# A change to a kernel

A Trainium2 kernel in raw Bass. Each change is traced through the code before it is run; then its result is given, and at the end why.

## The inputs

From the reference program:

~~~python
kernel_name = 'mk_prb_d1_jaxref_r4_d58d8e'
_drawn_inputs = setup_inputs
def setup_inputs(seed: int=0):
    np.random.seed(seed)
    _w = jnp.asarray
    def _L0_attn_setup():
        import jax, jax.numpy as jnp
        import numpy as np
        D_MODEL = 256
        N_HEADS = 16
        D_HEAD = D_MODEL // N_HEADS
        SEQ = 1024
        BATCH = 1
        key = jax.random.key(seed)
        kx, kq, kk, kv, ko = jax.random.split(key, 5)
        scale = (1.0 / D_MODEL) ** 0.5
        return {'x': jax.random.normal(kx, (BATCH, SEQ, D_MODEL), dtype=jnp.float32), 'W_Q': jax.random.normal(kq, (D_MODEL, D_MODEL), dtype=jnp.float32) * scale, 'W_K': jax.random.normal(kk, (D_MODEL, D_MODEL), dtype=jnp.float32) * scale, 'W_V': jax.random.normal(kv, (D_MODEL, D_MODEL), dtype=jnp.float32) * scale, 'W_o': jax.random.normal(ko, (D_MODEL, D_MODEL), dtype=jnp.float32) * scale}
    _L0_attn_in = _L0_attn_setup()
    def _L0_ffn_setup():
        import jax, jax.numpy as jnp
        import numpy as np
        E = 16
        F_C = 2.0
        D = 256
        I = 4 * D
        IS = 2 * D
        B, S = (4, 256)
        key = jax.random.key(seed)
        ks = jax.random.split(key, 8)
        w = 0.02
        return {'hidden_states': jax.random.normal(ks[0], (B, S, D), dtype=jnp.float32), 'gate_w': jax.random.normal(ks[1], (E, D), dtype=jnp.float32) * w, 'Wg': jax.random.normal(ks[2], (E, I, D), dtype=jnp.float32) * w, 'Wu': jax.random.normal(ks[3], (E, I, D), dtype=jnp.float32) * w, 'Wd': jax.random.normal(ks[4], (E, D, I), dtype=jnp.float32) * w, 'Sg': jax.random.normal(ks[5], (IS, D), dtype=jnp.float32) * w, 'Su': jax.random.normal(ks[6], (IS, D), dtype=jnp.float32) * w, 'Sd': jax.random.normal(ks[7], (D, IS), dtype=jnp.float32) * w}
    _L0_ffn_in = _L0_ffn_setup()
    _d = {'L0_attn_x': _L0_attn_in['x'], 'L0_attn_W_Q': _L0_attn_in['W_Q'], 'L0_attn_W_K': _L0_attn_in['W_K'], 'L0_attn_W_V': _L0_attn_in['W_V'], 'L0_attn_W_o': _L0_attn_in['W_o'], 'L0_ffn_gate_w': _L0_ffn_in['gate_w'], 'L0_ffn_Wg': _L0_ffn_in['Wg'], 'L0_ffn_Wu': _L0_ffn_in['Wu'], 'L0_ffn_Wd': _L0_ffn_in['Wd'], 'L0_ffn_Sg': _L0_ffn_in['Sg'], 'L0_ffn_Su': _L0_ffn_in['Su'], 'L0_ffn_Sd': _L0_ffn_in['Sd']}
    _x0 = _d['L0_attn_x']
    _d['L0_attn_x'] = jax.random.normal(jax.random.fold_in(jax.random.key(seed), 1), (1, 4096, 256), dtype=_x0.dtype)
    del _x0
    return _d
def setup_inputs(seed=0):
    import zlib
    import numpy as np
    out = dict(_drawn_inputs(seed))
    spreads = {}
    factors = {'L0_ffn_gate_w': 8.0,
     'L0_ffn_Wg': 8.0,
     'L0_ffn_Wu': 8.0,
     'L0_ffn_Wd': 8.0,
     'L0_attn_W_Q': 8.0,
     'L0_attn_W_K': 8.0,
     'L0_attn_W_V': 8.0,
     'L0_attn_W_o': 8.0,
     'L0_ffn_Sg': 8.0,
     'L0_ffn_Su': 8.0,
     'L0_ffn_Sd': 8.0}
    for name, (base, spread) in spreads.items():
        noise = np.random.default_rng([zlib.crc32(name.encode()), seed]).standard_normal(out[name].shape)
        drawn = base * np.exp(spread * noise) if base else spread * noise
        out[name] = jnp.asarray(drawn.astype(out[name].dtype))
    for name, factor in factors.items():
        out[name] = (out[name] * factor).astype(out[name].dtype)
    return out
~~~

## The kernel

This version passes the check below. Parts that the changes do not touch are left out, as marked.

~~~python
import concourse.bass as bass
from concourse import mybir
from contextlib import ExitStack
F32 = mybir.dt.float32
BF16 = mybir.dt.bfloat16
I32 = mybir.dt.int32
U32 = mybir.dt.uint32
ACT = mybir.ActivationFunctionType
ALU = mybir.AluOpType
AX = mybir.AxisListType
P = 128
T = 4096
D = 256
DC = D // P
H = 16
DH = D // H
# ... lines 17 to 21 left out
GT = 512
NG = T // GT
TG = GT // P
VW = 32
HG = 4
NHG = H // HG
TERMS = [(0, 0), (0, 1), (1, 0), (1, 1), (0, 2), (2, 0)]
KR = len(TERMS) * DH
KM = KR + 3
# ... lines 31 to 33 left out
class Core:
    def __init__(self, nc, ctx):
        self.nc, self.ctx = nc, ctx
    def sb(self, name, shape, dt=F32):
        return self.ctx.enter_context(self.nc.sbuf_tensor(name, shape, dt))
    def bank(self, name, dt=F32, n=1):
        return self.ctx.enter_context(self.nc.psum_tensor(name, [P, 512 * n], dt))
    def sem(self, name):
        return self.ctx.enter_context(self.nc.semaphore(name))
class Chain:
    def __init__(self, eng, sem, per=0, i=0):
        self.eng, self.sem, self.n, self.first = eng, sem, 0, (i * per if per else 0)
        self.per = per
    def __call__(self, ins):
        self.n += 1
        ins.then_inc(self.sem, 1)
        self.eng.wait_ge(self.sem, self.first + self.n)
    def done(self):
        assert not self.per or self.n == self.per, self.n
def wait_alone(k, eng, sem, value):
    eng.wait_ge(sem, value)
    eng.sem_inc(k.s_alone[eng.engine], 1)
def constants(nc, k):
    k.identf = k.sb("identf", [P, P])
    k.identb = k.sb("identb", [P, P], BF16)
    k.before = k.sb("before", [P, P], BF16)
# ... lines 60 to 62 left out
    k.maskkq = k.sb("maskkq", [P, P], BF16)
    s = k.sem("s_const")
    with nc.Block() as block:
        @block.gpsimd
        def _(eng):
            fills = [(k.identf, 0.0), (k.identb, 0.0), (k.onesf, 1.0), (k.onesb, 1.0), (k.before, 1.0),
                     (k.maskqk, 0.0), (k.maskkq, 0.0)]
# ... lines 70 to 72 left out
            for buf, op, base, ch, st, fill in [
                (k.identf, ALU.not_equal, 0, 1, -1, 1.0),
                (k.identb, ALU.not_equal, 0, 1, -1, 1.0),
                (k.before, ALU.is_gt, 0, -1, 1, 0.0),
                (k.maskqk, ALU.is_ge, 0, 1, -1, NEG),
                (k.maskkq, ALU.is_ge, 0, -1, 1, NEG),
# ... lines 79 to 81 left out
def project(nc, k, x, wq, wk, wv, gate):
    ctx = ExitStack()
    c = Core(nc, ctx)
    with ctx:
        X = [c.sb(f"p_x{s}", [P, TG, D]) for s in range(2)]
        XN = [c.sb(f"p_xn{s}", [P, TG, D]) for s in range(2)]
        XS = [c.sb(f"p_xs{s}", [P, DC, GT]) for s in range(2)]
# ... lines 89 to 91 left out
        PTS = [c.sb(f"p_parts{s}", [P, 4, 3, GT], BF16) for s in range(2)]
        R = c.sb("p_rest", [P, 4, GT])
# ... lines 94 to 103 left out
        s_w = c.sem("p_w")
        s_x = [c.sem(f"p_sx{s}") for s in range(2)]
        s_ve, s_sd, s_xn, s_dve = (c.sem(f"p_{n}") for n in ("ve", "sd", "xn_", "dve"))
        s_tab = c.sem("p_tab")
        s_tr, s_xs, s_qk, s_v, s_vev = (c.sem(f"p_{n}") for n in ("tr", "xs", "qk", "v", "vev"))
        s_hi, s_r, s_mid, s_lo = (c.sem(f"p_{n}") for n in ("hi", "r", "mid", "lo"))
        s_xt = [c.sem(f"p_xt{s}") for s in range(2)]
        s_vst = [c.sem(f"p_vst{s}") for s in range(2)]
        s_pst = [c.sem(f"p_pst{s}") for s in range(2)]
        s_vp = c.sem("p_vp")
# ... lines 114 to 116 left out
        with nc.Block() as block:
            @block.sync
            def _(eng):
                for s in range(2):
                    eng.dma_start(X[s][:, :, :], xg[s]).then_inc(s_x[s], 16)
                for n, w in enumerate((wq, wk)):
# ... lines 123 to 127 left out
                def group(i, s, load):
# ... lines 129 to 135 left out
                    eng.dma_start(k.XT[:, :, bass.ds(g * GT, GT)], XS[s][:, :, :]).then_inc(s_xt[s], 16)
                    wait_alone(k, eng, s_vev, 4 * (g + 1) + 2)
                    eng.dma_start(vdg[g], VP[s][:, :, :, :].rearrange("p k h w -> p k (h w)")).then_inc(s_vst[s], 16)
                    for m in range(4):
                        wait_alone(k, eng, s_lo, 4 * g + m + 1 + 4)
                        eng.dma_start(k.qkd[m // 2, :, (m % 2) * P:(m % 2 + 1) * P, bass.ds(g * GT, GT)]
# ... lines 142 to 153 left out
            def _(eng):
# ... lines 155 to 220 left out
            def _(eng):
# ... lines 222 to 249 left out
            def _(eng):
# ... lines 251 to 261 left out
            def _(eng):
# ... lines 263 to 289 left out
def route(nc, k):
    ctx = ExitStack()
    c = Core(nc, ctx)
    with ctx:
# ... lines 294 to 328 left out
        s_d, s_lg, s_exp, s_cn, s_cp, s_bis = (c.sem(f"r_{n}") for n in ("d", "lg", "exp", "scn", "scp", "bis"))
        s_dq, s_io, s_msk, s_pre, s_oh, s_ohf, s_acc, s_idf, s_ids, s_fin, s_idx = (
            c.sem(f"r_{n}") for n in ("dq", "io", "msk", "pre", "oh", "ohf", "acc", "sidf", "ids", "fin", "idx"))
        s_one = c.sem("r_sone")
# ... lines 333 to 335 left out
        with nc.Block() as block:
            @block.gpsimd
            def _(eng):
# ... lines 339 to 346 left out
            def _(eng):
# ... lines 348 to 350 left out
            def _(eng):
# ... lines 352 to 358 left out
            def _(eng):
# ... lines 360 to 383 left out
                ch(eng.tensor_tensor(ABV[:, :, :], SC[:, :, :], th, ALU.is_gt))
                eng.tensor_tensor(EQU[:, :, :], SC[:, :, :], th, ALU.is_equal).then_inc(s_msk, 1)
                ch(eng.memset(RUN[:, :, :], 1.0))
                ch(eng.memset(RUN[:, :, 0:1], 0.0))
                eng.wait_ge(s_pre, 1)
                for S, tot, loc in ((SA, pA, pAb), (SE, pE, pEb)):
                    ch(eng.tensor_tensor_scan(flat(S), flat(RUN), tot[:, :], 0.0, ALU.mult, ALU.add))
                ch(eng.tensor_copy(CN[:, :], SA[:, :, NT - 1]))
                for S, tot, loc in ((SA, pA, pAb), (SE, pE, pEb)):
                    ch(eng.tensor_tensor(flat(S), flat(S), tot[:, :], ALU.subtract))
                    ch(eng.tensor_tensor(flat(S), flat(S), loc[:, :], ALU.add))
                ch(eng.tensor_tensor(SE[:, :, :], SE[:, :, :], bt(CN[:, :, None], [P, E, NT]), ALU.add))
                for S, M in ((SA, ABV), (SE, EQU)):
                    ch(eng.tensor_scalar(flat(S), flat(S), -float(T), None, ALU.add))
                    ch(eng.tensor_tensor(flat(S), flat(S), flat(M), ALU.mult))
                ch(eng.tensor_tensor(flat(SL), flat(SA), flat(SE), ALU.add))
                ch(eng.tensor_scalar(flat(SLI), flat(SL), float(T), None, ALU.add))
                ch(eng.tensor_scalar(flat(HII), flat(SLI), 5, None, ALU.logical_shift_right))
                ch(eng.tensor_copy(flat(HI), flat(HII)))
                ch(eng.tensor_scalar(flat(HII), flat(SLI), 31, None, ALU.bitwise_and))
                ch(eng.tensor_copy(flat(LO), flat(HII)))
                eng.wait_ge(s_io, 4)
                eng.sem_inc(s_ohf, 2)
                with eng.Fori(0, NT // 2) as i:
                    for s in range(2):
                        t = 2 * i + s
                        eng.wait_ge(s_ohf, t + 1)
                        eng.tensor_tensor(ONE[s][:, :, :], bt(IOTA[:, None, 0:16], [P, E, 16]),
                                          bt(HI[:, :, bass.ds(t, 1)], [P, E, 16]), ALU.is_equal).then_inc(s_one, 1)
                        eng.tensor_tensor(OLO[s][:, :, :], bt(IOTA[:, None, :], [P, E, 32]),
                                          bt(LO[:, :, bass.ds(t, 1)], [P, E, 32]), ALU.is_equal)
                        eng.wait_ge(s_one, t + 1)
                        eng.tensor_scalar(OHI[s][:, :, 0, :], ONE[s][:, :, :], PCOL[:, 0:1], None, ALU.mult)
                        eng.tensor_scalar(OHI[s][:, :, 1, :], ONE[s][:, :, :], TROW[:, bass.ds(t, 1)], None,
                                          ALU.mult).then_inc(s_oh, 1)
                eng.wait_ge(s_acc, 1)
                eng.tensor_copy(IDF[:, :], pI[0:32, :]).then_inc(s_idf, 1)
                eng.wait_ge(s_fin, 1)
                eng.tensor_copy(IDU[:, :], pF[0:16, :]).then_inc(s_ids, 1)
            @block.tensor
            def _(eng):
                with eng.Fori(0, 31) as i:
                    eng.wait_ge(s_cn, i + 1)
                    eng.matmul(pC[:, 0:E], k.onesf[:, :], CN[:, :], start=True, stop=True).then_inc(s_cp, 1)
                eng.wait_ge(s_msk, 2)
                for ps, w, m in ((pA, k.onesb, ABV), (pAb, k.before, ABV), (pE, k.onesb, EQU), (pEb, k.before, EQU)):
                    last = eng.matmul(ps[:, :], w[:, :], flat(m), start=True, stop=True)
                last.then_inc(s_pre, 1)
                eng.wait_ge(s_io, 4)
                eng.matmul(pI[0:32, :], ZB[:, 0:32], ZB[:, :], start=True, stop=False, skip_group_check=True)
                with eng.Fori(0, NT // 2) as i:
                    for s in range(2):
                        t = 2 * i + s
                        eng.wait_ge(s_oh, t + 1)
                        for e in range(E):
                            last = eng.matmul(pI[0:32, e * 32:(e + 1) * 32],
                                              OHI[s][:, e, :, :].rearrange("p a b -> p (a b)"),
                                              OLO[s][:, e, :], start=False, stop=False, skip_group_check=True)
                        last.then_inc(s_ohf, 1)
                eng.matmul(pI[0:32, :], ZB[:, 0:32], ZB[:, :], start=False, stop=True,
                           skip_group_check=True).then_inc(s_acc, 1)
                eng.wait_ge(s_idf, 1)
                for a in range(2):
                    last = eng.matmul(pF[0:16, :], k.identf[0:32, 16 * a:16 * a + 16], IDF[:, :],
                                      start=a == 0, stop=a == 1)
                last.then_inc(s_fin, 1)
def attend(nc, k):
    ctx = ExitStack()
    c = Core(nc, ctx)
    NQ = T // GT
    NB = TG
    NKB = T // P
    BLOCKS = [NB * (j + 1) for j in range(NQ)]
    BEFORE = [sum(BLOCKS[:j]) for j in range(NQ)]
    ALL = sum(BLOCKS)
    with ctx:
        KT = c.sb("a_k", [KM, HG, T], BF16)
        QT = [c.sb(f"a_q{n}", [KM, HG, GT], BF16) for n in range(4)]
        V = c.sb("a_v", [P, NKB, HG * VW])
        PR = [c.sb(f"a_p{n}", [P, HG, GT]) for n in range(2)]
# ... lines 464 to 470 stand in the diff
        pM = [c.bank(f"a_pm{n}") for n in range(3)]
        pS = [c.bank(f"a_ps{n}", n=2) for n in range(2)]
# ... lines 473 to 501 stand in the diff
        def fetch_q(eng, g, j):
            for n, (tq, _) in enumerate(TERMS):
                eng.dma_start(QT[j % 4][n * DH:(n + 1) * DH, :, :],
                              qv[0, tq, :, bass.ds(g * HG, HG), j * GT:(j + 1) * GT]).then_inc(s_q[j % 4], 16)
        def fetch_kv(eng, g, n):
            for m, (_, tk) in enumerate(TERMS):
                eng.dma_start(KT[m * DH:(m + 1) * DH, :, n * GT:(n + 1) * GT],
                              qv[1, tk, :, bass.ds(g * HG, HG), n * GT:(n + 1) * GT]).then_inc(s_kv[n], 16)
            eng.dma_start(V[:, n * NB:(n + 1) * NB, :],
                          vv[:, n * NB:(n + 1) * NB, bass.ds(g * HG * VW, HG * VW)]).then_inc(s_kv[n], 16)
        KV = 16 * (len(TERMS) + 1)
        QS = 16 * len(TERMS)
        def store_rows(eng, g, j):
# ... lines 515 to 524 stand in the diff
                for n in range(3):
# ... lines 526 to 533 stand in the diff
                    nxt = (g + 1) % NHG
                    for j in range(NQ):
                        wait_alone(k, eng, s_pv, g * ALL + BEFORE[j] + 2)
# ... lines 537 to 552 stand in the diff
                for n in range(3):
                    eng.wait_ge(s_q[n], QS * (1 + 2 * NHG))
# ... lines 555 to 567 stand in the diff
                        _, j, h, r, kc = u
                        w = GT if kc < j else (r + 1) * P
                        eng.tensor_reduce(MP[j % 2][:, h * NB + r, kc:kc + 1], ps[:, 0:w], AX.X,
# ... lines 571 to 583 stand in the diff
                        v = ps[:, :].rearrange("p (b h w) -> p b h w", b=NB, w=VW)
                        eng.wait_ge(s_as[j % 2], g * (16 * NQ // 2) + 16 * (j // 2) + 16)
                        eng.reciprocal(RD[j % 2][:, :, :], v[:, :, :, DH]).then_inc(s_rd, 1)
                        eng.wait_ge(s_rd, g * NQ + j + 1)
# ... lines 588 to 614 stand in the diff
                    n = 0
                    for j in range(NQ):
                        for b in range(NB * (j + 1)):
                            off = max(0, b - NB * j) * P
                            for a in range(2):
                                eng.wait_ge(s_st, g * 2 * ALL + 2 * n + a + 1)
                                eng.wait_ge(s_pv, g * ALL + n + 1)
                                eng.activation(PR[b % 2][:, 2 * a:2 * a + 2, off:GT],
                                               pS[a][:, :].rearrange("p (h n) -> p h n", h=2)[:, :, off:GT],
                                               ACT.Exp).then_inc(s_ex, 1)
                            n += 1
                        eng.wait_ge(s_pv, g * ALL + n + 2)
                        eng.copy(OT[j % 2][:, :], pO[:, :]).then_inc(s_ev, 1)
            @block.tensor
            def _(eng):
                def use(g, n, u):
                    ps = pM[n % 3]
                    if g is None:
# ... lines 633 to 638 stand in the diff
                        q = QT[j % 4][0:KR, h, r * P:(r + 1) * P]
                        last = eng.matmul(ps[:, 0:w], q, KT[0:KR, h, kc * GT:kc * GT + w], start=True, stop=kc < j)
# ... lines 641 to 647 stand in the diff
                        for r in range(NB):
# ... lines 649 to 655 stand in the diff
                eng.sem_inc(s_pv, 2)
# ... lines 657 to 680 stand in the diff
                        if b == 0:
                            eng.wait_ge(s_ev, g * NQ + j + 1)
                        for h in range(HG):
                            last = eng.matmul(pO[h * VW:(h + 1) * VW, off:GT], V[:, b, h * VW:(h + 1) * VW],
# ... lines 685 to 709 stand in the diff
        self.G = [c.sb(f"{name}_g{s}", [P, GT]) for s in range(2)]
        self.HT = [c.sb(f"{name}_h{s}", [P, IC, GT]) for s in range(2)]
        self.pG = [c.bank(f"{name}_pg{s}") for s in range(2)]
        self.pU = [c.bank(f"{name}_pu{s}") for s in range(2)]
        self.pO = [c.bank(f"{name}_po{s}") for s in range(2)]
        self.s_gu, self.s_gl, self.s_h, self.s_o, self.s_oe = (
            c.sem(f"{name}_{n}") for n in ("gu", "gl", "h", "o", "oe"))
    def act(self, eng, n):
        for ic in range(self.IC):
            eng.wait_ge(self.s_gu, n * self.IC + ic + 1)
            eng.wait_ge(self.s_h, n * self.IC + ic + 1)
            eng.activation(self.G[ic % 2][:, :], self.pG[ic % 2][:, :], ACT.Gelu).then_inc(self.s_gl, 1)
    def dve(self, eng, n, s):
        for ic in range(self.IC):
            eng.wait_ge(self.s_gl, n * self.IC + ic + 1)
            eng.tensor_tensor(self.HT[s][:, ic, :], self.G[ic % 2][:, :], self.pU[ic % 2][:, :],
                              ALU.mult).then_inc(self.s_h, 1)
    def up(self, eng, n, ic, wg, wu, rhs):
        eng.wait_ge(self.s_h, n * self.IC + ic + 1)
        for ps, w in ((self.pG, wg), (self.pU, wu)):
            for d in range(DC):
                last = eng.matmul(ps[ic % 2][:, :], w(d, ic), rhs(d), start=d == 0, stop=d == DC - 1)
        last.then_inc(self.s_gu, 1)
    def rows(self, eng, lhs, rhs, first=False, last=False):
        for t in range(TG):
            ins = eng.matmul(self.pO[t // 2][:, (t % 2) * D:(t % 2 + 1) * D], lhs(t), rhs,
                             start=first and t % 2 == 0, stop=last, skip_group_check=True)
        return ins
    def down(self, eng, n, s, ic, wd, first, last):
        eng.wait_ge(self.s_h, n * self.IC + ic + 1 + 2)
        ins = self.rows(eng, lambda t: self.HT[s][:, ic, t * P:(t + 1) * P], wd(ic), first, last)
        if last:
            ins.then_inc(self.s_o, 1)
def mix(nc, k, x, wo, sg, su, sd, out):
    ctx = ExitStack()
    c = Core(nc, ctx)
    IC = IS // P
    with ctx:
        net = Network(c, "m", IC)
        WG = c.sb("m_wg", [P, DC, IS])
        WU = c.sb("m_wu", [P, DC, IS])
        WD = c.sb("m_wd", [P, IC, D])
        WO = c.sb("m_wo", [P, DC, D])
        X = [c.sb(f"m_x{s}", [P, TG, D]) for s in range(2)]
        A = [c.sb(f"m_a{s}", [P, TG, D]) for s in range(2)]
        AT = [c.sb(f"m_at{s}", [P, DC, GT]) for s in range(2)]
        O = [c.sb(f"m_o{s}", [P, TG, D]) for s in range(2)]
        pT = [c.bank(f"m_pt{n}") for n in range(DC)]
        s_w = c.sem("m_w")
        s_in = [c.sem(f"m_in{s}") for s in range(2)]
        s_out = [c.sem(f"m_out{s}") for s in range(2)]
        s_t, s_at = (c.sem(f"m_{n}") for n in ("t", "sat"))
        xg = x.rearrange("a (g k p) d -> (a g) p k d", k=TG, p=P)
        og = out.rearrange("a (g k p) d -> (a g) p k d", k=TG, p=P)
        ag = k.attn.rearrange("(g k p) d -> g p k d", k=TG, p=P)
        with nc.Block() as block:
            @block.sync
            def _(eng):
                def fetch(g, s):
                    eng.dma_start(A[s][:, :, :], ag[g]).then_inc(s_in[s], 16)
                    eng.dma_start(X[s][:, :, :], xg[g]).then_inc(s_in[s], 16)
                fetch(0, 0)
                for buf, w in ((WG, sg), (WU, su), (WD, sd), (WO, wo)):
                    eng.dma_start(buf[:, :, :], w.rearrange("(c p) n -> p c n", p=P)).then_inc(s_w, 16)
                fetch(1, 1)
                for s in range(2):
                    eng.sem_inc(s_out[s], 16)
                def store(i, s):
                    wait_alone(k, eng, net.s_oe, TG * (2 * i + s + 1) + TG)
                    eng.dma_start(og[2 * i + s], O[s][:, :, :]).then_inc(s_out[s], 16)
                with eng.Fori(0, NG // 2 - 1) as i:
                    for s in range(2):
                        store(i, s)
                        fetch(2 * i + s + 2, s)
                for s in range(2):
                    store(NG // 2 - 1, s)
                    eng.wait_ge(s_out[s], 16 * (NG // 2 + 1))
            @block.scalar
            def _(eng):
                with eng.Fori(0, NG // 2) as i:
# ... lines 790 to 796 left out
            def _(eng):
# ... lines 798 to 809 left out
            def _(eng):
# ... lines 811 to 814 left out
                with eng.Fori(0, NG // 2) as i:
                    for s in range(2):
                        g = 2 * i + s
                        rhs = lambda d: k.XT[:, d, bass.ds(g * GT, GT)]
# ... lines 819 to 831 left out
                        for d in range(DC):
                            net.rows(eng, lambda t: AT[s][:, d, t * P:(t + 1) * P], WO[:, d, :], first=d == 0)
# ... lines 834 to 837 left out
def experts(nc, k, wg, wu, wd, out):
# ... lines 839 to 841 left out
    with ctx:
# ... lines 843 to 847 left out
        XT = [c.sb(f"e_xt{s}", [P, DC, GT]) for s in range(2)]
# ... lines 849 to 853 left out
        s_w = [c.sem(f"e_sw{s}") for s in range(2)]
        s_ig = [c.sem(f"e_sig{s}") for s in range(2)]
        s_iy = [c.sem(f"e_siy{s}") for s in range(2)]
        s_g = [c.sem(f"e_sg{s}") for s in range(2)]
        s_t, s_xt, s_w4, s_sc, s_add = (c.sem(f"e_{n}") for n in ("t", "sxt", "w4", "sc", "add"))
        iv = k.idx.rearrange("e (p t) -> e p t", t=TG)
        rows = out.rearrange("a t d -> (a t) d")
# ... lines 861 to 863 left out
        with nc.Block() as block:
            @block.sync
            def _(eng):
# ... lines 867 to 869 left out
                def tokens(bufs, sem, e, s):
                    eng.dma_start(bufs[s][:, :], iv[e]).then_inc(sem[s], 16)
# ... lines 872 to 890 left out
            def _(eng):
# ... lines 892 to 899 left out
                with eng.Fori(0, E // 2) as i:
                    for s in range(2):
# ... lines 902 to 907 left out
                        for t in range(TG):
                            eng.indirect_dma_start(out=rows, out_offset=bass.IndirectOffsetOnAxis(
# ... lines 910 to 916 left out
            def _(eng):
# ... lines 918 to 928 left out
            def _(eng):
# ... lines 930 to 944 left out
            def _(eng):
# ... lines 946 to 975 left out
def program(nc, x, wq, wk, wv, wo, gate, wg, wu, wd, sg, su, sd, out):
    with ExitStack() as ctx:
# ... lines 978 to 984 left out
        k.SC = k.sb("scores", [P, E, NT])
        k.s_alone = {e: k.sem(f"alone_{n}") for n, e in (("dve", nc.vector.engine), ("pool", nc.gpsimd.engine), ("sp", nc.sync.engine))}
# ... lines 987 to 992 left out
def kernel(**inputs):
# ... lines 994 to 996 left out
    def turned(name):
        return np.ascontiguousarray(np.swapaxes(np.asarray(inputs[name]), -1, -2))
    laid = {
# ... lines 1000 to 1004 left out
        "gate": turned("L0_ffn_gate_w"),
        "wg": turned("L0_ffn_Wg"),
        "wu": turned("L0_ffn_Wu"),
        "wd": turned("L0_ffn_Wd"),
        "sg": turned("L0_ffn_Sg"),
        "su": turned("L0_ffn_Su"),
        "sd": turned("L0_ffn_Sd"),
# ... lines 1012 to 1019 left out
~~~

## The check

Each version is built for the chip and then run in the instruction-level simulator with its race detector on. The run must end, and the outputs must be finite and agree with the reference within bounds. A version can fail by a data race, a semaphore race, a deadlock, NaN or inf, wrong values, a read of memory that it has not written, or a refusal by the build. The simulator fills memory that was never written with NaN and refuses most reads of bytes that still belong to an earlier tile. The race detector takes semaphore waits and drains, with what follows from them, as order. Queue order serves between TensorE's matmuls and transposes, except in the row-tile case below; on another engine it does not order a compute instruction's write after an earlier compute instruction's read, whatever the distance. It also counts as data races, when nothing orders them, two engines on one PSUM bank and 32-partition quadrant, reads included; two matmuls from different row tiles of one tiling mode into one bank and quadrant; and two Pool instructions in which different Q7 cores both read or both write the same 16 partitions, the cores being counted from each operand's start partition. A wait on an engine's compute instruction covers its earlier compute instructions. Most reads of SBUF or PSUM bytes last written under another tensor's name are refused, padding included.

## Change 1, to the kernel above

~~~diff
--- before.py
+++ after.py
@@ -464,7 +464,7 @@
         MP = [c.sb(f"a_mp{n}", [P, HG * NB, NQ]) for n in range(2)]
         NM = [c.sb(f"a_nm{n}", [P, HG * NB]) for n in range(2)]
         R1 = c.sb("a_r1", [HG * NB, P])
-        NB3 = [c.sb(f"a_nb{n}", [HG * NB, 3, P], BF16) for n in range(2)]
+        NB3 = [c.sb(f"a_nb{n}", [HG * NB, 3, P], BF16) for n in range(4)]
         OT = [c.sb(f"a_ot{n}", [P, GT]) for n in range(2)]
         RD = [c.sb(f"a_rd{n}", [P, NB, HG]) for n in range(2)]
         AN = [c.sb(f"a_an{n}", [P, NB, HG * DH]) for n in range(2)]
@@ -473,29 +473,42 @@
         pO = c.bank("a_po")
         s_kv = [c.sem(f"a_kv{n}") for n in range(NQ)]
         s_q = [c.sem(f"a_sq{n}") for n in range(4)]
-        s_one, s_mb, s_mf, s_nm, s_sp, s_nb, s_nq = (c.sem(f"a_{n}") for n in ("one", "mb", "mf", "snm", "sp", "snb", "nq"))
+        s_one, s_mb, s_mf, s_nm, s_sp, s_nb = (c.sem(f"a_{n}") for n in ("one", "mb", "mf", "snm", "sp", "snb"))
+        s_nq = [c.sem(f"a_nq{n}") for n in range(4)]
         s_st, s_ex, s_pv, s_ev, s_rd = (c.sem(f"a_{n}") for n in ("st", "ex", "pv", "ev", "srd"))
         s_as = [c.sem(f"a_as{n}") for n in range(2)]
         def units(j):
             return [(h, r, kc) for kc in range(j + 1) for h in range(HG) for r in range(NB)]
-        def place(j):
-            jn = (j + 1) % NQ
-            n = NB * (j + 1)
-            lists = [[] for _ in range(n)]
-            todo = [("unit", jn) + u for u in units(jn)]
-            a, b = (0, n - 2) if jn else (12, n - 6)
-            for m, u in enumerate(todo):
-                lists[a + m * (b - a) // len(todo)].append(u)
-            if j:
-                lists[1].insert(0, ("out", j - 1))
-            lists[n - 1 if jn else b].append(("max", jn))
+        AHEAD = 3
+        START = 8
+        RATE, LAST_RATE = 4.6, 5.0
+        SPAN = 5
+        UNITS = {t: [("unit", t) + u for u in units(t)] for t in range(NQ)}
+        def plan():
+            lists = [[] for _ in range(ALL)]
+            at, room = ALL, 0.0
+            for t in [*range(AHEAD - 1, -1, -1), *range(NQ - 1, AHEAD - 1, -1)]:
+                due, rate = (ALL - 2, LAST_RATE) if t < AHEAD else (BEFORE[t] - SPAN, RATE)
+                if at > due:
+                    at, room = due, rate
+                lists[at + 1].append(("max", t))
+                for u in reversed(UNITS[t]):
+                    while room < 1 and at > 0:
+                        at, room = at - 1, room + rate
+                    room -= 1
+                    lists[at].insert(0, u)
+            for t in range(NQ - 1):
+                lists[BEFORE[t + 1] + 1].insert(0, ("out", t))
+            assert all(u[1] >= AHEAD for ls in lists[:BEFORE[-1] + START] for u in ls if u[0] == "unit")
             return lists
-        PLAN = [place(j) for j in range(NQ)]
+        PLAN = plan()
         TAIL = [("out", NQ - 1)]
-        USES = [u for j in range(NQ) for ls in PLAN[j] for u in ls] + TAIL
+        USES = [u for ls in PLAN for u in ls] + TAIL
         PER = len(USES)
-        FIRST = [("unit", 0) + u for u in units(0)] + [("max", 0)]
+        FIRST = [u for t in range(AHEAD) for u in UNITS[t] + [("max", t)]]
         F = len(FIRST)
+        def turned(g, t):
+            return t if g is None else g * NQ + (t if t >= AHEAD else NQ + t)
         qv = k.qkd.rearrange("a t (h d) n -> a t d h n", d=DH)
         vv = k.vd.rearrange("(b p) w -> p b w", p=P)
         av = k.attn.rearrange("(b p) w -> p b w", p=P)
@@ -515,10 +528,14 @@
             wait_alone(k, eng, s_mf, g * PER + F + USES.index(("out", j)) + 1 + 3)
             eng.dma_start(av[:, j * NB:(j + 1) * NB, bass.ds(g * HG * DH, HG * DH)],
                           AN[j % 2][:, :, :]).then_inc(s_as[j % 2], 16)
-        def store_max(eng, b):
+        def store_max(eng, g, t):
+            if g is None:
+                eng.wait_ge(s_nb, t + 1)
+            else:
+                wait_alone(k, eng, s_nb, turned(g, t) + 1)
             for n in range(3):
-                eng.dma_start(QT[b[1] % 4][KR + n:KR + n + 1, :, :].rearrange("o h n -> o (h n)"),
-                              NB3[b[1] % 2][:, n, :]).then_inc(s_nq, 16)
+                eng.dma_start(QT[t % 4][KR + n:KR + n + 1, :, :].rearrange("o h n -> o (h n)"),
+                              NB3[t % 4][:, n, :]).then_inc(s_nq[t % 4], 16)
         with nc.Block() as block:
             @block.sync
             def _(eng):
@@ -526,8 +543,8 @@
                     fetch_q(eng, 0, n)
                 for n in range(NQ):
                     fetch_kv(eng, 0, n)
-                eng.wait_ge(s_nb, 1)
-                store_max(eng, (0, 0))
+                for t in range(AHEAD):
+                    store_max(eng, None, t)
                 for n in range(2):
                     eng.sem_inc(s_as[n], 16)
                 with eng.Fori(0, NHG) as g:
@@ -537,16 +554,16 @@
                         fetch_q(eng, g if j + 3 < NQ else nxt, (j + 3) % NQ)
                         if j:
                             store_rows(eng, g, j - 1)
+                        if AHEAD <= j + 1 < NQ:
+                            store_max(eng, g, j + 1)
                         if j < NQ - 1:
-                            wait_alone(k, eng, s_nb, g * NQ + j + 2)
-                            store_max(eng, (0, j + 1))
                             continue
                         for n in range(NQ):
-                            if n == 6:
-                                wait_alone(k, eng, s_nb, g * NQ + NQ + 1)
-                                store_max(eng, (0, 0))
+                            if n in (4, 6):
+                                store_max(eng, g, (n - 4) // 2)
                             wait_alone(k, eng, s_pv, g * ALL + BEFORE[j] + NB * (n + 1) + 2)
                             fetch_kv(eng, nxt, n)
+                        store_max(eng, g, AHEAD - 1)
                         store_rows(eng, g, j)
                 for n in range(2):
                     eng.wait_ge(s_as[n], 16 * (NQ // 2 * NHG + 1))
@@ -555,13 +572,14 @@
                 eng.wait_ge(s_q[3], QS * 2 * NHG)
                 for n in range(NQ):
                     eng.wait_ge(s_kv[n], KV * (NHG + 1))
-                eng.wait_ge(s_nq, 48 * (NQ * NHG + 1))
+                for n in range(4):
+                    eng.wait_ge(s_nq[n], 48 * (2 * NHG + (n < AHEAD)))
             @block.gpsimd
             def _(eng):
                 eng.memset(KT[KR:KM, :, :], 1.0).then_inc(s_one, 1)
             @block.vector
             def _(eng):
-                def use(g, n, u, step):
+                def use(g, n, u):
                     ps = pM[n % 3]
                     eng.wait_ge(s_mb, (g * PER + F if g is not None else 0) + n + 1)
                     if u[0] == "unit":
@@ -571,13 +589,13 @@
                                           ALU.max).then_inc(s_mf, 1)
                     elif u[0] == "max":
                         j = u[1]
-                        nb = NB3[j % 2]
+                        nb = NB3[j % 4]
                         eng.tensor_copy(nb[:, 0, :], ps[0:HG * NB, 0:P]).then_inc(s_sp, 1)
-                        eng.wait_ge(s_sp, 2 * step + 1)
+                        eng.wait_ge(s_sp, 2 * turned(g, j) + 1)
                         eng.tensor_tensor(R1[:, :], ps[0:HG * NB, 0:P], nb[:, 0, :], ALU.subtract).then_inc(s_mf, 1)
                         eng.wait_ge(s_mf, (g * PER + F if g is not None else 0) + n + 1 + 3)
                         eng.tensor_copy(nb[:, 1, :], R1[:, :]).then_inc(s_sp, 1)
-                        eng.wait_ge(s_sp, 2 * step + 2)
+                        eng.wait_ge(s_sp, 2 * turned(g, j) + 2)
                         eng.tensor_tensor(nb[:, 2, :], R1[:, :], nb[:, 1, :], ALU.subtract).then_inc(s_nb, 1)
                     else:
                         j = u[1]
@@ -588,27 +606,19 @@
                         eng.tensor_tensor(AN[j % 2][:, :, :].rearrange("p b (h d) -> p b h d", h=HG), v[:, :, :, 0:DH],
                                           RD[j % 2][:, :, :, None].to_broadcast([P, NB, HG, DH]),
                                           ALU.mult).then_inc(s_mf, 1)
-                def rows(g, n, u, step):
+                def rows(g, n, u):
                     if u[0] == "unit" and u[1:] == (u[1],) + units(u[1])[-1]:
                         j = u[1]
                         eng.wait_ge(s_mf, (g * PER + F if g is not None else 0) + n + 1 + 3)
                         eng.tensor_reduce(NM[j % 2][:, :], MP[j % 2][:, :, 0:j + 1], AX.X, ALU.max,
                                           negate=True).then_inc(s_nm, 1)
                 for n, u in enumerate(FIRST):
-                    use(None, n, u, 0)
-                    rows(None, n, u, 0)
+                    use(None, n, u)
+                    rows(None, n, u)
                 with eng.Fori(0, NHG) as g:
-                    n = 0
-                    for j in range(NQ):
-                        for ls in PLAN[j]:
-                            for u in ls:
-                                step = g * NQ + j + 1
-                                use(g, n, u, step)
-                                rows(g, n, u, step)
-                                n += 1
-                    for u in TAIL:
-                        use(g, n, u, 0)
-                        n += 1
+                    for n, u in enumerate(USES):
+                        use(g, n, u)
+                        rows(g, n, u)
             @block.scalar
             def _(eng):
                 with eng.Fori(0, NHG) as g:
@@ -633,6 +643,8 @@
                         eng.wait_ge(s_mf, n + 1)
                     else:
                         eng.wait_ge(s_mf, g * PER + F + (n + 1 if n > 2 else n + 3))
+                    if u == UNITS.get(u[1], [None])[0]:
+                        operands(0 if g is None else g + (u[1] < AHEAD), u[1])
                     if u[0] == "unit":
                         _, j, h, r, kc = u
                         w = GT if kc < j else (r + 1) * P
@@ -641,7 +653,7 @@
                         if kc == j:
                             last = eng.matmul(ps[:, w - P:w], k.identb[:, :], k.maskqk[:, :], start=False, stop=True)
                     elif u[0] == "max":
-                        eng.wait_ge(s_nm, g * NQ + (u[1] or NQ) + 1 if g is not None else 1)
+                        eng.wait_ge(s_nm, turned(g, u[1]) + 1)
                         last = eng.transpose(ps[0:HG * NB, 0:P], NM[u[1] % 2][:, :], k.identf[:, :])
                     else:
                         eng.wait_ge(s_ev, g * NQ + u[1] + 2)
@@ -649,7 +661,7 @@
                             last = eng.transpose(ps[:, r * P:(r + 1) * P], OT[u[1] % 2][:, r * P:(r + 1) * P],
                                                  k.identf[:, :])
                     last.then_inc(s_mb, 1)
-                def operands(g, j, extra=0):
+                def operands(g, j):
                     eng.wait_ge(s_q[j % 4], QS * (2 * g + j // 4 + 1))
                     eng.wait_ge(s_kv[j], KV * (g + 1))
                 eng.sem_inc(s_mf, 3)
@@ -657,24 +669,22 @@
                 eng.sem_inc(s_ex, 2)
                 eng.sem_inc(s_ev, 1)
                 eng.wait_ge(s_one, 1)
-                operands(0, 0)
                 for n, u in enumerate(FIRST):
                     use(None, n, u)
                 with eng.Fori(0, NHG) as g:
-                    n = 0
+                    n = [0]
                     blk = 0
-                    def scores(j, b, blk):
+                    def scores(j, b, blk, a):
                         off = max(0, b - NB * j) * P
-                        for a in range(2):
-                            eng.wait_ge(s_ex, g * 2 * ALL + 2 * blk + a - 2 + 1 + 2)
-                            for h in (2 * a, 2 * a + 1):
-                                col = (h % 2) * GT
-                                last = eng.matmul(pS[a][:, col + off:col + GT], KT[0:KM, h, b * P:(b + 1) * P],
-                                                  QT[j % 4][0:KM, h, off:GT], start=True, stop=b < NB * j)
-                                if b >= NB * j:
-                                    last = eng.matmul(pS[a][:, col + off:col + off + P], k.identb[:, :],
-                                                      k.maskkq[:, :], start=False, stop=True)
-                            last.then_inc(s_st, 1)
+                        eng.wait_ge(s_ex, g * 2 * ALL + 2 * blk + a - 2 + 1 + 2)
+                        for h in (2 * a, 2 * a + 1):
+                            col = (h % 2) * GT
+                            last = eng.matmul(pS[a][:, col + off:col + GT], KT[0:KM, h, b * P:(b + 1) * P],
+                                              QT[j % 4][0:KM, h, off:GT], start=True, stop=b < NB * j)
+                            if b >= NB * j:
+                                last = eng.matmul(pS[a][:, col + off:col + off + P], k.identb[:, :],
+                                                  k.maskkq[:, :], start=False, stop=True)
+                        last.then_inc(s_st, 1)
                     def product(j, b, blk):
                         off = max(0, b - NB * j) * P
                         eng.wait_ge(s_ex, g * 2 * ALL + 2 * blk + 2 + 2)
@@ -685,25 +695,25 @@
                                               PR[b % 2][:, h, off:GT], start=b == 0, stop=b == NB * j + NB - 1,
                                               skip_group_check=True)
                         last.then_inc(s_pv, 1)
+                    def beside(us):
+                        for u in us:
+                            use(g, n[0], u)
+                            n[0] += 1
                     for j in range(NQ):
-                        eng.wait_ge(s_nq, 48 * (g * NQ + j + 1))
-                        nb = NB * (j + 1)
-                        for b in range(nb):
-                            scores(j, b, blk + b)
-                            if b == 0 and j < NQ - 1:
-                                operands(g, j + 1)
-                            if j == NQ - 1 and b == 12:
-                                operands(g + 1, 0)
+                        eng.wait_ge(s_nq[j % 4], 48 * (2 * g + j // 4 + 1))
+                        for b in range(BLOCKS[j]):
+                            us = PLAN[blk]
+                            q = (len(us) + 2) // 4
+                            scores(j, b, blk, 0)
+                            beside(us[:q])
+                            scores(j, b, blk, 1)
+                            beside(us[q:2 * q])
                             if b:
-                                product(j, b - 1, blk + b - 1)
-                            for u in PLAN[j][b]:
-                                use(g, n, u)
-                                n += 1
-                        product(j, nb - 1, blk + nb - 1)
-                        blk += nb
-                    for u in TAIL:
-                        use(g, n, u)
-                        n += 1
+                                product(j, b - 1, blk - 1)
+                            beside(us[2 * q:])
+                            blk += 1
+                        product(j, b, blk - 1)
+                    beside(TAIL)
 class Network:
     def __init__(self, c, name, IC):
         self.IC = IC
~~~

### Trace

1. The hunks, in order.
- `NB3` grows from 2 to 4 buffers of [16, 3, 128] bf16.
- `s_nq` becomes four semaphores. `place(j)` gives way to one `plan()` over 144 blocks. `FIRST` now holds turns 0 to 2, and `turned` numbers the turns.
- `store_max(g, t)` waits on `s_nb` itself and uses `QT[t % 4]`, `NB3[t % 4]` and `s_nq[t % 4]`.
- Sync: three initial stores; in the loop, stores at `j + 1`, at n = 4 and 6, and after the KV loop; the final waits follow.
- Vector: `step` becomes `turned(g, j)` in the `s_sp` counts, `nb = NB3[j % 4]`, and one flat loop over `USES`.
- Tensor: `operands` moves into `use`, the `s_nm` count uses `turned`, `scores` is split by `a`, and `beside` interleaves the uses.

2. Constants: NQ = 8, NB = 4, NHG = 4, BEFORE = 0, 4, 12, 24, 40, 60, 84, 112, ALL = 144. Turn t has 16(t+1) units. `plan` walks t = 2, 1, 0, 7, 6, 5, 4, 3 backward.
- t=2: due 142, 48 units at 5 a block, blocks 142 down to 133, 2 room left; max in 143.
- t=1: max in `lists[134]`; 2 units in 133, then down to 127.
- t=0: max in 128; blocks 126 to 123.
- t=7: due 107; 128 units reach block 80; max in 108.
- t=6: due 79; blocks 79 to 55; max in 80.
- t=5: blocks 55 to 34; max in 56.
- t=4: blocks 34 to 17; max in 35.
- t=3: blocks 17 to 3; max in 18.
No index leaves 0..143, and all units find room. The assert covers lists before 112 + 8 = 120; turn 0 starts at 123, so it holds. Each max stands after its last unit and before its scores: 18 < 24, 35 < 40, 56 < 60, 80 < 84, 108 < 112.

3. Do the counters follow that order? The maxima run 0, 1, 2, then 3..7, 0, 1, 2 per group. `turned` gives 0, 1, 2, then 8g+3..8g+7, 8g+8, 8g+9, 8g+10. That is the order of the increments of `s_nm` and `s_nb`, and of the pairs on `s_sp`. `eng.wait_ge(s_nm, turned(g, u[1]) + 1)` therefore names the right reduction, and the `s_sp` waits 2·turned+1 and +2 name its own copies. F = 99; `s_mf` and `s_mb` still advance by one a use.

4. Do turn-ahead units see their operands? `operands(0 if g is None else g + (u[1] < AHEAD), u[1])` runs at each turn's first unit. For t=0 at block 123 it waits `s_q[0]` for 2(g+1)+1 fetches and `s_kv[0]` for g+2. Sync fetched Q 0 at j=5, and fetches KV 0 after 4 products of j=7 (block 115). t=1 at block 127 needs KV 1, fetched after 8 products; t=2 at 133 needs KV 2, after 12. All three fetches stand before `if n in (4, 6)` can stop sync. t=3 at block 3 needs Q 3, fetched at j=0, whose wait asks only for earlier groups' products. t=4 at 17, 5 at 34, 6 at 55 and 7 at 80 find fetches gated on 4, 12, 24 and 40 products. Lower chunks were awaited by earlier turns, so no wait here points forward.

5. Can a fetch overwrite operands still in use? QT[0] for the next turn 0 is refilled once j=4's products are done; their `s_pv` also covers the earlier scores. KT chunk n is refilled after products through block 4n+3 of j=7, while turn 7's units ended by 107. Ahead units read chunks 0 to 2 in their new contents only. QT rows 96 to 98 are rewritten at j=2..6 for turn j+1, whose buffer last served turn j-3; the j=7 stores reuse turns 4, 5 and 6. All those scores are covered by the `s_pv` wait sync has passed.

6. `NB3[t % 4]`: does a copy of turn t+4 meet the DMA of turn t? The DVE max waits `s_mb`; before that PE passed `eng.wait_ge(s_nq[j % 4], 48 * (2 * g + j // 4 + 1))` for turn t. For instance max 4 in 35 follows PE's wait for turn 0, max 7 in 108 follows that for turn 3 at 24, and next max 0 in 128 follows that for turn 4. The next group's max 3 follows the wait for turn 7. The counts agree: `s_nq[0]` gets 48 initially, 96 with turn 4, 144 with next turn 0; `s_nq[3]` gets 48, 96. The final values are 48·9 for n < 3 and 48·8 for n = 3. New increments begin only after `s_pv` carries the older PE wait, which closes the shared-semaphore question.

7. `MP` and `NM` have two slots, and a DVE write is not ordered after an earlier DVE read by the queue. Turn 2's first `MP[0]` write is far past turn 0's reduction: 32 units of turn 1 lie between. PE's wait on `s_mf` for use n-3 precedes the `s_mb` that DVE awaits, and completing that later DVE instruction covers the reduction. The same chain covers R1. `NM[t % 2]` is rewritten after DVE has waited past the PE transpose of max t-2; every max precedes the last unit of turn t+1. RAW inside a max keeps its `s_sp` and `s_mf` waits.

8. Could sync, DVE and PE wait in a ring? At j=2 sync waits for out 1 (block 13), then max 3 (block 18), then 24 products; no PE step up to block 24 needs more from sync than Q 3, 4 and 5, already issued. The pattern repeats through j=6. At j=7 it waits for out 6 (block 113), KV 0..3, max 0 (128), 20 products, KV 4, 24 products, KV 5, max 1 (134), and so on, then max 2 (143) and the tail. PE needs none of KV 4..7 before the next group. Out j on DVE needs the rows store of j-2, whose sync iteration j-1 waits only on earlier blocks. Out 1 of the next group needs store 7, behind TAIL only.

9. Does the new interleave stall the Scalar engine? `scores(…, a)` for block blk waits for the activation of blk-1 on `pS[a]`. That activation needs products through blk-3, and PE issued product blk-2 in the preceding block. `product(j, b - 1, blk - 1)` has the correct number because `blk` is raised later; after the loop `product(j, b, blk - 1)` is the last block. Out t runs in block b=1 of turn t+1, after the copy can start, and the b=0 product waits `s_ev`.

10. PSUM: `pM[n % 3]` is reused under the unchanged `s_mf` waits, with the first three uses of a group waiting for all before them. Uses between the `scores` halves lie in other banks, so no open group in `pS` or `pO` loses bits. The Trainium skill (PSUM) says that a first matmul clears only its own bank and quadrants. Matmul shapes are unchanged, so row tiles do not alter.

11. Space and names: NB3 adds 1,536 bytes a partition, small; three semaphores are added. `operands` is defined before `FIRST` is traced. For a max or out tuple the comparison with a unit tuple is false, so no stray wait arises. QT rows for turns 0 to 2 are written by `store_max(eng, None, t)` before their scores' `s_nq` wait.

12. No fault was found. The riskiest new access is the early refill and read of KT for the next group's units; `eng.wait_ge(s_kv[j], KV * (g + 1))` inside `operands`, with the `s_pv` gate in sync, closes it. The forecast is a pass; lines left out keep a small doubt.

Verdict before the run: it passes the check (chance of passing: 88 in 100).

### Result

The version passed the check.

## Why change 1 passed

A near version failed with a data race:

~~~text
RaceCondition: Single-core race (core 0)
WRITE(a_nb0) without proper synchronization with prior op READ(a_nb0) that updates a_nq0 to 16, but this WRITE only waited on a_nq0 >= 0. The prior op is SDMA packets on HWDGE queue of SP (qSPDynamicHW) engines 0,1,2,3,4,5,6,7,8,9,10,11,12,13,14,15 (#144 on engine 0).
Prior Instruction I-1324 :  SP DMACopy wait:S[a_snb]>=1 out=[dt.bfloat16@a_q0_set+196608:[[2048, 1], [128, 16], [1, 128]]] in=[dt.bfloat16@a_nb0_set:[[384, 16], [1, 1], [1, 128]]] queue=qSPDynamicHW mode=Copy oob_is_err=True cce_op=AluOpType.bypass single_packet=False ant_dge_precooked=False  update:S[a_nq0]+=16
[cut]
~~~

From that version to this one (the hunks that bear on the fault; one other is left out):

~~~diff
--- before.py
+++ after.py
@@ -465,5 +465,5 @@
         NM = [c.sb(f"a_nm{n}", [P, HG * NB]) for n in range(2)]
         R1 = c.sb("a_r1", [HG * NB, P])
-        NB3 = [c.sb(f"a_nb{n}", [HG * NB, 3, P], BF16) for n in range(2)]
+        NB3 = [c.sb(f"a_nb{n}", [HG * NB, 3, P], BF16) for n in range(4)]
         OT = [c.sb(f"a_ot{n}", [P, GT]) for n in range(2)]
         RD = [c.sb(f"a_rd{n}", [P, NB, HG]) for n in range(2)]
@@ -475,5 +475,5 @@
         s_q = [c.sem(f"a_sq{n}") for n in range(4)]
         s_one, s_mb, s_mf, s_nm, s_sp, s_nb = (c.sem(f"a_{n}") for n in ("one", "mb", "mf", "snm", "sp", "snb"))
-        s_nq = [c.sem(f"a_nq{n}") for n in range(2)]
+        s_nq = [c.sem(f"a_nq{n}") for n in range(4)]
         s_st, s_ex, s_pv, s_ev, s_rd = (c.sem(f"a_{n}") for n in ("st", "ex", "pv", "ev", "srd"))
         s_as = [c.sem(f"a_as{n}") for n in range(2)]
@@ -536,5 +536,5 @@
             for n in range(3):
                 eng.dma_start(QT[t % 4][KR + n:KR + n + 1, :, :].rearrange("o h n -> o (h n)"),
-                              NB3[t % 2][:, n, :]).then_inc(s_nq[t % 2], 16)
+                              NB3[t % 4][:, n, :]).then_inc(s_nq[t % 4], 16)
         with nc.Block() as block:
             @block.sync
@@ -590,5 +590,5 @@
                     elif u[0] == "max":
                         j = u[1]
-                        nb = NB3[j % 2]
+                        nb = NB3[j % 4]
                         eng.tensor_copy(nb[:, 0, :], ps[0:HG * NB, 0:P]).then_inc(s_sp, 1)
                         eng.wait_ge(s_sp, 2 * turned(g, j) + 1)
@@ -701,5 +701,5 @@
                             n[0] += 1
                     for j in range(NQ):
-                        eng.wait_ge(s_nq[j % 2], 48 * (g * (NQ // 2) + j // 2 + 1))
+                        eng.wait_ge(s_nq[j % 4], 48 * (2 * g + j // 4 + 1))
                         for b in range(BLOCKS[j]):
                             us = PLAN[blk]
~~~

The place most easily broken is the reuse of the row buffers that the SP queue's DMAs read. The change computes the maxima of a group's first three turns before that group begins (`AHEAD = 3`), so the max of turn 2 is computed in `FIRST`, before the tensor engine has waited on any `s_nq`.

In the near version `nb = NB3[j % 2]`, so turn 2 writes `a_nb0`, the buffer of turn 0, while the DMAs of turn 0 may still read it. The message says so: the prior READ(`a_nb0`) is an `SP DMACopy` with `wait:S[a_snb]>=1`, that is turn 0's store, and the WRITE "only waited on a_nq0 >= 0". The write is likely turn 2's first copy in `FIRST`; the message cuts off before naming it.

With `NB3[j % 4]` the next writer of turn 0's buffer is turn 4's max, in block 35. Before it the tensor engine has passed `eng.wait_ge(s_nq[j % 4], 48 * (2 * g + j // 4 + 1))` for turn 0, and the vector engine's `s_mb` wait carries that order. One semaphore per buffer makes the full 48 mean that those three DMAs have landed. The rule comes from the message and the DMA skill page: only the full completion count shows a DMA finished.

On a chip. No chip run of this version is shown, and a pass in the simulator leaves that open.

The trace in hindsight. Step 6 decided it: it asked about a DMA of turn t against the copy of turn t+4 and closed it with the tensor engine's `s_nq` wait carried through `s_mb`, which is the protection that the near version lacked. Recounted: the plan's blocks for the maxima (18, 35, 56, 80, 108, 128, 134, 143), F = 99, and the final counts 48·9 and 48·8 all hold. The pass settles the doubts of steps 4, 5, 8 and 9 about early operands and rings of waits for the simulator.

To carry over. When a change computes something more turns ahead, recount for each buffer a DMA reads which later turn writes it next, and find the completion wait, at the full count, that this writer inherits.
